# Linear attention, layer norms and a top-one mixture-of-experts feed-forward layer

A Trainium2 kernel in raw Bass, and a series of changes to it. Each change is traced through the code, then its result is given.

The kernel takes 4096 tokens as 32 tiles of 128, in 8 groups of four. For each group the tensor engine forms query projections, numerators and denominators of linear attention, the scalar engine evaluates exponentials and inverses, and the vector engine normalises, adds the residual, computes layer-norm statistics and picks one expert per token. Pool scatters the normalised rows into `sorted_rows`, ordered by expert. A second loop over 39 tiles loads those rows, transposes them, applies the chosen expert's two matmuls with Gelu, adds the residual, normalises, and scatters each row back to its token. Every engine has its own program, and counted semaphores alone order the reuse of PSUM banks and SBUF slots between them.

## The inputs

The reference program's inputs, by name, type and shape:

~~~text
L0_attn_x: float32 [4, 1024, 128]
L0_attn_w_qkv: float32 [128, 384]
L0_attn_proj_matrix: float32 [16, 8, 32]
L0_attn_w_out: float32 [128, 128]
L0_attn_b_out: float32 [128]
L0_ffn_wr: float32 [128, 8]
L0_ffn_br: float32 [8]
L0_ffn_w1: float32 [8, 128, 512]
L0_ffn_b1: float32 [8, 512]
L0_ffn_w2: float32 [8, 512, 128]
L0_ffn_b2: float32 [8, 128]
~~~

## The kernel

This version passes the check below. Parts that the changes do not touch are left out, as marked.

~~~python
from contextlib import ExitStack
import concourse.bass as bass
from concourse import mybir
F32 = mybir.dt.float32
F32R = mybir.dt.float32r
BF16 = mybir.dt.bfloat16
I32 = mybir.dt.int32
ALU = mybir.AluOpType
ACT = mybir.ActivationFunctionType
AX = mybir.AxisListType
ENG = mybir.EngineType
P = 128
LN_EPS = 1e-5
DEN_EPS = 1e-8
def build(nc, x, w_qkv, proj, w_out, b_out, wr, br, w1, b1, w2, b2, out):
    B, N, D = x.shape
    H, HD, F = proj.shape
    E, _, FF = w1.shape
    T = B * N // P
    TB = N // P
    GT = 4
    G = T // GT
    NF = H * F
    C = NF // P
    HC = H // C
    CD = HC * HD
    FC = FF // P
    NT = T + E - 1
    CAP = B * N + P
    RW = D + 4
    NO_TOKEN = 1 << 20
# ... lines 32 to 35 left out
    sorted_rows = nc.dram_tensor("sorted_rows", [E * CAP, RW], F32, kind="Internal").ap()
    ctx = ExitStack()
    with ctx:
        def sb(name, shape, dt=F32):
            return ctx.enter_context(nc.sbuf_tensor(name, shape, dt))
        def sem(name):
            return ctx.enter_context(nc.semaphore(name))
        pair = [ctx.enter_context(nc.psum_tensor(f"pair{i}", [P, 1024], F32)) for i in range(3)]
        bank = [pair[i // 2][:, (i % 2) * 512:(i % 2 + 1) * 512] for i in range(6)]
        bank += [ctx.enter_context(nc.psum_tensor(f"bank{i}", [P, 512], F32)) for i in range(6, 8)]
# ... lines 46 to 70 left out
        WB = 6
        w1_slot = sb("w1_slot", [P, WB, FF])
        WX = FF + D + FC
        w2_sb = sb("w2_sb", [P, E * WX])
        w2_parts = w2_sb[:, :].rearrange("p (e x) -> p e x", e=E)
        b1_rows = sb("b1_rows", [E * FC, P])
        minus_half = sb("minus_half", [P, 6])
        apart = sb("apart", [P, 408])
        region = sb("region", [P, E])
        region_up = sb("region_up", [P, E])
        x_all = sb("x_all", [P, T, D])
        xT_all = sb("xT_all", [P, 2, T * P], F32R)
        KB = 4
        kfeat = sb("kfeat", [P, KB, NF])
        VB = 2 * GT
# ... lines 86 to 90 left out
        QB = 4
        XR = 4
# ... lines 93 to 138 left out
        PR = 8
        PC = 3
        NPF = E * CAP // (P * PR * PC)
        assert NPF * P * PR * PC == E * CAP
        pad_rows = sb("pad_rows", [P, PR, RW])
        XS = 13
        xs = sb("xs", [P, XS, RW])
        xs_more = x_all[:, :, :].rearrange("p t d -> p (t d)")[:, 0:(NT - XS) * RW].rearrange("p (t w) -> p t w", w=RW)
        xsT = sb("xsT", [P, 3, P])
        stats3 = sb("stats3", [P, 6])
        mv3 = sb("mv3", [P, NT, 2])
        ve3 = sb("ve3", [P, NT])
        rstd3 = sb("rstd3", [P, NT])
        ln_eps = sb("ln_eps", [P, 1])
        log3 = sb("log3", [P, 3])
# ... lines 154 to 211 left out
        den_pre = sem("den_pre")
        attn_pre = sem("attn_pre")
        log_ready = sem("log_ready")
        inv_ready = sem("inv_ready")
        newton_ready = sem("newton_ready")
        rden_ready = sem("rden_ready")
        attnT_ready = sem("attnT_ready")
        out_pre = sem("out_pre")
        res_ready = sem("res_ready")
        stats_ready = sem("stats_ready")
        mv_ready = sem("mv_ready")
        ve_ready = sem("ve_ready")
        rstd_ready = sem("rstd_ready")
# ... lines 225 to 261 left out
        TAB_E, TAB_A, TAB_B, TAB_C = 8, 14, 33, 49
        def reach(eng, s, count):
            if not isinstance(count, int) or count > 0:
                eng.wait_ge(s, count)
        def offset(eng, kind, table, t, most, first=TAB_A):
            if t == 0:
                eng.wait_ge(tab_step, first)
            if t == NA:
                eng.wait_ge(tab_step, TAB_B)
            if t == NB:
                eng.wait_ge(tab_step, TAB_C)
            return nc.values_load(table[0:1, t:t + 1], engines=(kind,), min_val=0, max_val=most,
                                  skip_runtime_bounds_check_because="made on the chip from counts that add up")
# ... lines 275 to 279 left out
        HALF = NF // 2
        UT, UB = T // 2, TB // 2
        def pair_sums(u):
            return u - (u + 1) // UB if u > 0 else 0
        def summed(u):
            return u % UB < UB - 1
        kv_spans = [(slice(0, HALF), slice(0, HALF)), (slice(512, 512 + HALF + D + E), slice(HALF, NF + D + E))]
        keys = [pair[i][:, :].rearrange("p (a f) -> p a f", a=2)[:, :, 0:HALF] for i in range(3)]
        values = [pair[i][:, 512 + HALF:512 + HALF + D + E] for i in range(3)]
        kvT_part = [pair[i][:, HALF:512] for i in range(3)]
        kv_bank, xT_bank = bank[6], bank[7]
        def kvT_pair(b):
            return ((b + 1) * TB + 4) % 3 if b < B - 1 else 2
        kexp = qexp
        hT = qfeat[:, 0, 1:4, :]
        q_bank = [bank[7], bank[0], bank[1], bank[2]]
        num_bank, den_bank = bank[3], bank[6]
        o_tiles = pair[2][:, :].rearrange("p (a f) -> p a f", a=2)[:, :, 0:2 * (D + E)].rearrange("p a (i f) -> p a i f", i=2)
        def rank_slots(g):
            return bank[5 if g < G - 3 else 7][:, 384:384 + (GT + 1) * E]
        xs_bank, h_bank, y_bank = [bank[0], bank[5]], [bank[1], bank[2], bank[7]], [bank[3], bank[6], bank[4]]
        TWO_FROM = 8
        THREE_BANKS = TWO_FROM + 2
        def hid(t):
            return h_bank[t % 2] if t < THREE_BANKS else h_bank[(t - THREE_BANKS + 2) % 3]
        def turned(t):
            return xs_bank[0 if t < TWO_FROM + 3 else (t - TWO_FROM) % 2][:, 0:P]
        GA, GB = 4, 6
        NA, NB = [-((E * (P - 1) - g * GT * P) // P) for g in (GA, GB)]
        assert NA < XS < NB < NT and (NT - XS) * RW <= T * D and (NB - XS) * RW <= 2 * GT * D
        BATCHES = [range(0, 6), range(29, 32), range(32, 34), range(34, 37)]
        ROOTS = [range(t, t + 4) for t in range(6, 26, 4)] + [range(26, 29)]
        ROOT_OF = {t: n for n, tiles in enumerate(ROOTS) for t in tiles}
        ROOT_STEPS = 12
        ROOT_FROM = {tiles[-1] + 1 + i: (n, 4 * i) for n, tiles in enumerate(ROOTS) for i in range(ROOT_STEPS // 4)}
        ALONE = BATCHES[-1][-1] + 1
        assert ALONE == NT - 2
        LAST_OF = {tiles[-1]: j for j, tiles in enumerate(BATCHES)}
        BATCH_OF = {t: j for j, tiles in enumerate(BATCHES) for t in tiles}
        LAST_ROWS = len(BATCHES[-1])
        MOST_ROWS = max(len(tiles) for tiles in BATCHES)
        NORMALISED_IN = {s: (s - 6,) for s in range(6, 28)}
        NORMALISED_IN |= {28: (22, 23), 29: (24,), 30: (25,), 31: (26,), 32: (27, 28), 33: (29, 30), 34: (31,), 35: (32, 33)}
        POWER_BEFORE = {27: 1, 30: 2, 34: 3}
        assert MOST_ROWS <= 6
        assert sorted(t for tiles in NORMALISED_IN.values() for t in tiles) == list(range(ALONE - LAST_ROWS))
        assert all(BATCHES[BATCH_OF[t]][-1] <= s if t in BATCH_OF else ROOTS[ROOT_OF[t]][-1] + 3 <= s
                   for s, tiles in NORMALISED_IN.items() for t in tiles)
        def row_slot(t):
            return xs[:, t, :] if t < XS else xs_more[:, t - XS, :]
        block = ctx.enter_context(nc.Block(no_gpsimd_drain=True))
        @block.sync
        def _(sp):
            def load_x(g):
                sp.dma_start(x_all[:, g * GT:(g + 1) * GT, :], x_groups[g]).then_inc(x_loaded[g], 16)
# ... lines 335 to 347 left out
            def prefill(n):
                sp.dma_start(empty_rows[n], pad_rows[:, :, :].rearrange("p r w -> p (r w)").unsqueeze(1).to_broadcast([P, PC, PR * RW])
                             ).then_inc(prefilled, 16)
# ... lines 351 to 358 left out
            def load_rows(t):
                reach(sp, xs_turned, t - XS + 1)
                at = offset(sp, ENG.SP, row_tab, t, E * CAP - P)
                sp.dma_start(row_slot(t), sorted_rows[bass.ds(at, P), :]).then_inc(xs_loaded[t % XS], 16)
# ... lines 363 to 397 left out
        def _(pool):
            g_ = nc.gpsimd
            g_.memset(ones_bf[:, :], 1.0)
            g_.memset(share[:, :], 1.0 / P).then_inc(ones_ready, 1)
            g_.memset(ident[:, :], 1.0).then_inc(zeroed, 1)
            g_.memset(head_mask[:, :], 1.0).then_inc(zeroed, 1)
            g_.memset(mean_of[:, :], 1.0 / D)
            g_.memset(zero[:, :], 0.0)
            g_.memset(minus_one[:, :], -1.0)
            g_.memset(den_eps[:, :], DEN_EPS)
            g_.memset(ln_eps[:, :], LN_EPS)
            pool.wait_ge(zeroed, 2)
            g_.affine_select(out=ident[:, :], in_=ident[:, :], compare_op=ALU.is_equal, fill=0.0, base=0,
                             pattern=[[-1, P]], channel_multiplier=1).then_inc(ident_ready, 1)
            g_.affine_select(out=head_mask[:, :], in_=head_mask[:, :], compare_op=ALU.is_ge, fill=0.0, base=0,
                             pattern=[[-HD, H]], channel_multiplier=1).then_inc(zeroed, 1)
            g_.memset(block_mask[:, :], 1.0).then_inc(zeroed, 1)
            g_.memset(before[:, :], 1.0).then_inc(zeroed, 1)
            pool.wait_ge(zeroed, 3)
            g_.affine_select(out=head_mask[:, :], in_=head_mask[:, :], compare_op=ALU.is_ge, fill=0.0, base=HD - 1,
                             pattern=[[HD, H]], channel_multiplier=-1).then_inc(mask_ready, 1)
            g_.memset(ones_kv[:, :], 1.0)
            g_.memset(onehot[:, :, :], 0.0)
            g_.memset(minus_half[:, :], -0.5)
            g_.memset(same_tile[:, :, :], 1.0).then_inc(zeroed, 1)
            g_.memset(ones_e[:, :], 1.0)
            g_.memset(tiles_end[:, :], 0.0)
            g_.memset(second_end[:, :], float(NA))
            pool.wait_ge(zeroed, 6)
            g_.memset(same_tile[:, :, 0:1], 0.0)
            g_.affine_select(out=before[:, :], in_=before[:, :], compare_op=ALU.is_gt, fill=0.0, base=0,
                             pattern=[[1, P]], channel_multiplier=-1)
            g_.affine_select(out=block_mask[:, :], in_=block_mask[:, :], compare_op=ALU.is_ge, fill=0.0, base=0,
                             pattern=[[0, 2 * C], [-F, HC], [0, HD]], channel_multiplier=1).then_inc(zeroed, 1)
            pool.wait_ge(zeroed, 7)
            g_.affine_select(out=block_mask[:, :], in_=block_mask[:, :], compare_op=ALU.is_ge, fill=0.0, base=F - 1,
                             pattern=[[0, 2 * C], [F, HC], [0, HD]], channel_multiplier=-1)
# ... lines 435 to 437 left out
            g_.iota(region_up[:, :], pattern=[[CAP, E]], base=1 - P, channel_multiplier=0,
                    allow_small_or_imprecise_dtypes=True).then_inc(pool_consts, 1)
            g_.memset(pad_rows[:, :, :], 0.0).then_inc(zeroed, 1)
            pool.wait_ge(zeroed, 8)
            g_.iota(pad_rows[:, :, D:D + 1].bitcast(I32), pattern=[[0, PR], [0, 1]], base=NO_TOKEN, channel_multiplier=0).then_inc(pads_ready, 1)
            g_.memset(x1[:, :, :, :], 0.0).then_inc(zeroed, 1)
            def residual_base(g):
                tiles = slice(g * GT, (g + 1) * GT)
                pool.wait_ge(x_turned, (g + 1) * GT)
                g_.tensor_tensor(x_all[:, tiles, :], x_all[:, tiles, :],
                                 bout_sb[:, :].unsqueeze(1).to_broadcast([P, GT, D]), ALU.add).then_inc(xb_done, 1)
            def score_base(g):
                tiles = slice(g * GT, (g + 1) * GT)
                at = g * GT % VB
                pool.wait_ge(v_ready, (g + 1) * GT)
                pool.wait_ge(wout_ready, 2)
                g_.tensor_tensor(x_score[:, tiles, :], vals[:, at:at + GT, D:D + E],
                                 bout_score[:, :].unsqueeze(1).to_broadcast([P, GT, E]), ALU.add).then_inc(xw_ready, 1)
            def inverse_deviation(g):
                par = g % 2
                pool.wait_ge(ve_ready, g + 1)
                reach(pool, x1_ready, GT * (g - 1))
                g_.tensor_tensor(rstd[:, par, :], var_eps[:, par, :], minus_half[:, 0:GT], ALU.pow).then_inc(rstd_ready, 1)
            def token_numbers(g):
                ring = g % XR
                if g == 0:
                    pool.wait_ge(zeroed, 9)
                if g >= XR:
                    pool.wait_ge(scattered[ring], 16 * GT * (g // XR))
                g_.iota(x1[:, ring, :, D:D + 1].bitcast(I32), pattern=[[P, GT], [0, 1]], base=g * GT * P,
                        channel_multiplier=1).then_inc(number_ready, 1)
            def scatter(g, tiles):
                ring = g % XR
                pool.wait_ge(dest_ready, g + 1)
                pool.wait_ge(number_ready, g + 1)
                if g == 0:
                    pool.wait_ge(prefilled, 16 * NPF)
                for i in tiles:
                    pool.wait_ge(x1_ready, GT * g + i + 1)
                    g_.indirect_dma_start(out=sorted_rows, out_offset=bass.IndirectOffsetOnAxis(ap=dest[:, ring, i:i + 1], axis=0),
                                          in_=x1[:, ring, i, :], in_offset=None).then_inc(scattered[ring], 16)
                    if g >= G - 3 and (i < GT - 1 or g == G - 1):
                        keep_apart()
            def group_step(s):
                if 0 <= s - 4 < G:
                    scatter(s - 4, range(GT))
                if 0 <= s - 2 < G:
                    inverse_deviation(s - 2)
                    token_numbers(s - 2)
            last_token = pool.to_reg(B * N - 1)
            def inverse_deviations(j):
                at = slice(BATCHES[j][0], BATCHES[j][-1] + 1)
                pool.wait_ge(ve3_ready, j + 1)
                g_.tensor_tensor(rstd3[:, at], ve3[:, at], minus_half[:, 0:len(BATCHES[j])], ALU.pow).then_inc(rstd3_ready, 1)
            kept = [0]
            def keep_apart():
                reach(pool, apart_set, kept[0])
                g_.memset(apart[:, :], 0.0).then_inc(apart_set, 1)
                kept[0] += 1
            def store(t):
                pool.wait_ge(y_ready, t + 1)
                g_.indirect_dma_start(out=out_rows, out_offset=bass.IndirectOffsetOnAxis(ap=row_slot(t)[:, D:D + 1].bitcast(I32), axis=0),
                                      in_=row_slot(t)[:, 0:D], in_offset=None, bounds_check=last_token,
                                      oob_is_err=False).then_inc(stored, 16)
                if t < 10:
                    keep_apart()
            def pair_sum(u):
                n = pair_sums(u)
                pool.wait_ge(k_done, 2 * u + 2)
                reach(pool, ksum_added, n - 1)
                at = 2 * u % KB
                g_.tensor_tensor(ksum[:, n % 2, :], kfeat[:, at, :], kfeat[:, at + 1, :], ALU.add).then_inc(ksum_ready, 1)
            for u in range(UT):
                if summed(u):
                    pair_sum(u)
                if u % 2:
                    score_base(u // 2)
            pool.wait_ge(const_in, 16 * 2)
            for g in range(G):
                residual_base(g)
# ... lines 518 to 537 left out
        def _(pe):
            mm = nc.tensor.matmul
            def keep_awake(n):
                for _ in range(n):
                    mm(bank[5][:, :], ones_bf[:, :], share[:, :].to_broadcast([P, 512]), start=True, stop=True)
# ... lines 543 to 551 left out
            def feature_weights(i, out):
                mm(out, wT[:, i, :], proj_diag[:, :, :].rearrange("p h f -> p (h f)"), start=True, stop=True).then_inc(w_feat_pre, 1)
# ... lines 554 to 590 left out
            def add_pair_sum(u):
                n = pair_sums(u)
                pe.wait_ge(ksum_ready, n + 1)
                add_to(1, lambda heads: ones_kv[:, :], ksum[:, n % 2, :], False, False).then_inc(ksum_added, 1)
# ... lines 595 to 611 left out
            def q_chunk(g, k):
                n = g * C + k
                reach(pe, q_done, n - QB + 1)
                if n in (1, 2):
                    pe.wait_ge(k_done, T - 1)
                    pe.wait_ge(v_ready, T - 1)
                mm(q_bank[n % QB][:, :], ones_bf[:, :], share[:, :].to_broadcast([P, 512]), start=True, stop=False)
                product(q_bank[n % QB], wq_part[:, :, k * P:(k + 1) * P], xT_all[:, :, g * 512:(g + 1) * 512],
                        [(slice(0, 512), slice(0, 512))], start=False).then_inc(q_pre, 1)
# ... lines 621 to 644 left out
            def attend_half(g, a, out, done):
                b = g * GT // TB
                for k in range(C):
                    heads = slice(k * CD, (k + 1) * CD)
                    at = (b * 2 + a) * D + k * CD
                    last = mm(out[heads, :], kv_diag[:, at:at + CD], qfeat[:, g % 2, k, :], start=True, stop=True, skip_group_check=True)
                last.then_inc(done, 1)
            def denominators(g):
                pe.wait_ge(q_done, C * (g + 1))
                pe.wait_ge(kv_kept, B)
                reach(pe, newton_ready, g)
                attend_half(g, 1, den_bank, den_pre)
            def numerators(g):
                reach(pe, attnT_ready, g)
                attend_half(g, 0, num_bank, attn_pre)
            def stay_awake(n, out):
                for _ in range(n):
                    mm(out, ones_bf[:, :], share[:, :].to_broadcast([P, 512]), start=True, stop=True)
            def project(g):
                pe.wait_ge(attnT_ready, g + 1)
                reach(pe, res_ready, g)
                reach(pe, mid_ready, g)
                for i in range(GT):
                    last = mm(o_tiles[:, i // 2, i % 2, :], attnT[:, g % 2, i * P:(i + 1) * P], wout_sb[:, :],
                              start=True, stop=True)
                last.then_inc(out_pre, 1)
            def ranks(g):
                pe.wait_ge(onehot_ready, g + 1)
                reach(pe, next_ready, g)
                reach(pe, row_ready, g)
                if g < G - 3:
                    pe.wait_ge(mid_ready, g + 2)
                mm(rank_slots(g), before[:, :], onehot[:, :, :].rearrange("p i e -> p (i e)"), start=True, stop=False)
                for i in range(GT):
                    last = mm(rank_slots(g)[:, (i + 1) * E:(GT + 1) * E], ones_bf[:, :],
                              onehot[:, i:i + 1, :].to_broadcast([P, GT - i, E]), start=False, stop=(i == GT - 1))
                last.then_inc(rank_pre, 1)
            def group_step(s):
                if 0 < s < G:
                    q_chunk(s, 0)
                    q_chunk(s, 1)
                    q_chunk(s, 2)
                if 0 <= s - 2 < G:
                    project(s - 2)
                if 0 <= s - 1 < G:
                    denominators(s - 1)
                    numerators(s - 1)
                if s < G:
                    q_chunk(s, 3)
                if 0 <= s - 3 < G:
                    ranks(s - 3)
            w_at = {}
            def weights_of(t):
                w_at[t] = offset(pe, ENG.PE, w_tab, t, (E - 1) * WX)
                if t == 0:
                    pe.wait_ge(ffn_in, 16 * (FC + 1))
            def turn(t):
                pe.wait_ge(xs_loaded[t % XS], 16 * (t // XS + 1))
                reach(pe, xsT_ready, t if t < TWO_FROM + 3 else t - 1)
                nc.tensor.transpose(turned(t), row_slot(t)[:, 0:D], ident[:, :]).then_inc(xs_turned, 1)
            def up(t):
                pe.wait_ge(xsT_ready, t + 1)
                pe.wait_ge(w1_loaded[t % WB], 16 * (t // WB + 1))
                reach(pe, hT_ready, FC * (t - 1 if t < THREE_BANKS else t - 2))
                if t == THREE_BANKS:
                    pe.wait_ge(row_ready, G)
                    pe.wait_ge(next_ready, G)
                for k in range(FC):
                    last = mm(hid(t)[:, k * P:(k + 1) * P], w1_slot[:, t % WB, k * P:(k + 1) * P], xsT[:, t % 3, :],
                              start=True, stop=True)
                last.then_inc(hid_pre, 1)
            def down(t):
                if t == 0:
                    pe.wait_ge(attnT_ready, G)
                if t == 2:
                    pe.wait_ge(res_ready, G)
                    pe.wait_ge(mid_ready, G)
                reach(pe, yx_ready, t - 2)
                for k in range(FC):
                    pe.wait_ge(hT_ready, FC * t + k + 1)
                    last = mm(y_bank[t % 3][:, 0:D], hT[:, t % 3, k * P:(k + 1) * P],
                              w2_sb[:, bass.ds(w_at[t] + k * D, D)], start=(k == 0), stop=(k == FC - 1))
                last.then_inc(y_pre, 1)
            def tile_step(s):
                if s <= TWO_FROM:
                    turn(s + 2)
                    weights_of(s + 2)
                    up(s + 1)
                if s >= TWO_FROM:
                    if s + 3 < NT:
                        turn(s + 3)
                        weights_of(s + 3)
                    if s + 2 < NT:
                        up(s + 2)
                down(s)
            for s in range(G):
                group_step(s)
            pe.wait_ge(q_done, C * (G - 1) + 2)
            stay_awake(3, bank[0])
            denominators(G - 1)
# ... lines 745 to 777 left out
        def _(act):
            a_ = nc.scalar
            a_.preload_act_table_set("natural_log_exp_and_others")
            act.wait_ge(w_turned, 2)
            a_.copy(wT[:, :, :].rearrange("p a b -> p (a b)"), bank[0][:, 0:2 * P]).then_inc(w_turn_kept, 1)
            act.wait_ge(ident_ready, 1)
            a_.copy(wkv_part[:, 0, NF:NF + D], wqkv_sb[:, 2 * D:3 * D]).then_inc(w_high, 1)
            def high_weights(part, of):
                a_.copy(part[:, 0, 0:NF], of).then_inc(w_high, 1)
            act.wait_ge(w_feat_pre, 1)
            high_weights(wkv_part, bank[2][:, :])
            def keep_xT(g):
                act.wait_ge(x_turned, (g + 1) * GT)
                a_.copy(xT_all[:, 0, g * 512:(g + 1) * 512], xT_bank[:, :]).then_inc(xT_high, 1)
            def exp_keys(t):
# ... lines 793 to 795 left out
                if t % 2:
                    a_.activation(e, keys[t % 3], ACT.Relu, bias=zero[:, :], scale=-1.0).then_inc(k_neg, 1)
                    act.wait_ge(k_neg, t // 2 + 1)
                    a_.activation(kexp[:, t % 3, :], kexp[:, t % 3, :], ACT.Exp, bias=zero[:, :], scale=-1.0).then_inc(k_exp, 1)
                else:
                    a_.activation(e, keys[t % 3], ACT.Exp).then_inc(k_exp, 1)
            def keep_values(t):
                if t >= VB:
                    act.wait_ge(kv_added, t - VB + 1)
                    act.wait_ge(xw_ready, (t - VB) // GT + 1)
                a_.copy(vals[:, t % VB, :], values[t % 3]).then_inc(v_ready, 1)
            def keep_kvT(b):
                act.wait_ge(kv_added, (b + 1) * TB)
                reach(act, kvT_turned, b)
                a_.copy(kvT[:, :], kv_bank[:, 0:2 * P]).then_inc(kvT_kept, 1)
            def exp_q(g, k):
                n = g * C + k
                act.wait_ge(q_pre, n + 1)
                reach(act, q_done, n - QB + 1)
                if n in (0, 2, 3):
                    act.wait_ge(k_done, (T - 2, 0, T - 1, T)[n])
                a_.activation(qexp[:, (n + 2) % QB, :], q_bank[n % QB][:, :], ACT.Exp, bias=minus_one[:, :]).then_inc(q_exp, 1)
            keep_xT(0)
            act.wait_ge(w_feat_pre, 2)
            high_weights(wq_part, bank[5][:, :])
            act.wait_ge(wout_turned, 1)
            a_.copy(woutT[:, :], bank[4][:, 0:P]).then_inc(woutT_ready, 1)
            for u in range(UT + 2):
                if u == UT + 1:
# ... lines 825 to 831 left out
                        keep_values(t)
                if u % 2 == 0 and u // 2 + 1 < G:
                    keep_xT(u // 2 + 1)
            def inverse(g):
                act.wait_ge(den_pre, g + 1)
                reach(act, rden_ready, g - 1)
                a_.activation(den_inv[:, g % 2, :], den_bank[:, :], ACT.Ln, bias=den_eps[:, :]).then_inc(log_ready, 1)
                act.wait_ge(log_ready, g + 1)
                a_.activation(den_inv[:, g % 2, :], den_inv[:, g % 2, :], ACT.Exp, bias=zero[:, :], scale=-1.0).then_inc(inv_ready, 1)
            def layer_norm(g, tiles=range(GT)):
                par = g % 2
                act.wait_ge(shift_ready, g + 1)
                act.wait_ge(number_ready, g + 1)
                for i in tiles:
                    a_.activation(x1[:, g % XR, i, 0:D], res[:, par, i, :], ACT.Identity,
                                  bias=shift[:, par, i:i + 1], scale=rstd[:, par, i:i + 1]).then_inc(x1_ready, 1)
            def group_step(s):
                if 0 < s < G:
                    exp_q(s, 0)
                    exp_q(s, 1)
                if s < G:
                    exp_q(s, 2)
                if 0 <= s - 3 < G:
                    layer_norm(s - 3)
                if 0 <= s - 1 < G:
                    inverse(s - 1)
                if s < G:
                    exp_q(s, 3)
            w_at = {}
            def keep_rows(t):
                act.wait_ge(xs_turned, t + 1)
                reach(act, hid_pre, t - 2)
                a_.copy(xsT[:, t % 3, :], turned(t)).then_inc(xsT_ready, 1)
                w_at[t] = offset(act, ENG.Activation, w_tab, t, (E - 1) * WX)
            def gelu(t):
                if t == 0:
                    act.wait_ge(b1_ready, 1)
                    act.wait_ge(attn_pre, G)
                reach(act, y_pre, t - 2)
                act.wait_ge(hid_pre, t + 1)
                for k in range(FC):
                    a_.activation(hT[:, t % 3, k * P:(k + 1) * P], hid(t)[:, k * P:(k + 1) * P], ACT.Gelu,
                                  bias=w2_sb[:, bass.ds(w_at[t] + (FF + D + k), 1)]).then_inc(hT_ready, 1)
            def tile_step(s):
                if s <= TWO_FROM:
                    keep_rows(s + 2)
                    gelu(s + 1)
                if s >= TWO_FROM:
                    if s + 3 < NT:
                        keep_rows(s + 3)
                    if s + 2 < NT:
                        gelu(s + 2)
            for s in range(G):
                group_step(s)
            inverse(G - 1)
            a_.preload_act_table_set("gelu_and_others")
            keep_rows(0)
            keep_rows(1)
# ... lines 890 to 905 left out
            def inverse_deviation(n, tiles):
                at = slice(tiles[0] - ALONE, tiles[-1] + 1 - ALONE)
                act.wait_ge(mv3_ready, tiles[-1] + 1)
                a_.activation(log3[:, at], mv3[:, tiles[0]:tiles[-1] + 1, 1], ACT.Ln, bias=ln_eps[:, :]).then_inc(log3_ready, 1)
                act.wait_ge(log3_ready, n + 1)
                a_.activation(inv3[:, at], log3[:, at], ACT.Exp, bias=zero[:, :], scale=-0.5).then_inc(inv3_ready, 1)
            inverse_deviation(0, (NT - 2,))
            inverse_deviation(1, (NT - 1,))
        @block.vector
        def _(dve):
# ... lines 916 to 921 left out
            v.tensor_tensor(wkv_part[:, 1, NF:NF + D], wqkv_sb[:, 2 * D:3 * D], wkv_part[:, 0, NF:NF + D].bitcast(F32),
                            ALU.subtract).then_inc(w_low, 1)
            def low_weights(part, of):
                v.tensor_tensor(part[:, 1, 0:NF], of, part[:, 0, 0:NF].bitcast(F32), ALU.subtract).then_inc(w_low, 1)
            dve.wait_ge(w_high, 2)
            low_weights(wkv_part, bank[2][:, :])
# ... lines 928 to 956 left out
            def keep_kv(b):
                dve.wait_ge(kvT_turned, b + 1)
                v.tensor_tensor(kv_diag[:, b * 2 * D:(b + 1) * 2 * D], kvT_part[kvT_pair(b)], block_mask[:, :],
                                ALU.mult).then_inc(kv_kept, 1)
# ... lines 961 to 963 left out
            dve.wait_ge(b1_turned, 1)
            v.tensor_copy(w2_parts[:, :, FF + D:WX], bank[6][:, 0:E * FC].rearrange("p (e c) -> p e c", e=E)).then_inc(b1_ready, 1)
            dve.wait_ge(wout_pre, 1)
            v.tensor_copy(wout_sb[:, D:D + E], bank[4][:, P:P + E]).then_inc(wout_ready, 1)
            v.tensor_copy(bout_score[:, :], bank[4][:, P + E:P + 2 * E]).then_inc(wout_ready, 1)
            dve.wait_ge(pool_consts, 1)
            dve.wait_ge(const_in, 16 * 2)
# ... lines 971 to 976 left out
            def q_features(g, k):
                n = g * C + k
                dve.wait_ge(q_exp, n + 1)
                reach(dve, attn_pre, g - 1)
                v.scalar_tensor_tensor(qfeat[:, g % 2, k, :], q_bank[n % QB][:, :], 1.0, qexp[:, (n + 2) % QB, :],
                                       ALU.max, ALU.min).then_inc(q_done, 1)
            q_features(0, 0)
            q_features(0, 1)
            keep_kv(B - 1)
            def newton_first(g):
                dve.wait_ge(inv_ready, g + 1)
                v.scalar_tensor_tensor(newton[:, :], den_bank[:, :], DEN_EPS, den_inv[:, g % 2, :],
                                       ALU.add, ALU.mult).then_inc(newton_ready, 1)
            def newton_second(g):
                dve.wait_ge(newton_ready, g + 1)
                v.scalar_tensor_tensor(newton[:, :], newton[:, :], 2.0, den_inv[:, g % 2, :],
                                       ALU.subtract, ALU.mult).then_inc(rden_ready, 1)
            def normalise(g):
                dve.wait_ge(rden_ready, g + 1)
                dve.wait_ge(attn_pre, g + 1)
                reach(dve, out_pre, g - 1)
                v.scalar_tensor_tensor(attnT[:, g % 2, :], num_bank[:, :], -1.0, newton[:, :],
                                       ALU.mult, ALU.mult).then_inc(attnT_ready, 1)
            def add_x(g):
                dve.wait_ge(out_pre, g + 1)
                dve.wait_ge(xb_done, g + 1)
                reach(dve, x1_ready, GT * (g - 1))
                v.tensor_tensor(res[:, g % 2, :, :].rearrange("p (a i) d -> p a i d", a=2), o_tiles[:, :, :, 0:D],
                                x_all[:, g * GT:(g + 1) * GT, :].rearrange("p (a i) d -> p a i d", a=2), ALU.add).then_inc(res_ready, 1)
# ... lines 1006 to 1010 left out
            def statistics(g, i):
                dve.wait_ge(res_ready, g + 1)
                v.bn_stats(stats[:, i, :], res[:, g % 2, i, :]).then_inc(stats_ready, 1)
            def moments(g, i):
                dve.wait_ge(stats_ready, GT * g + i + 1)
                v.bn_aggr(mean_var[:, g % 2, i, :], stats[:, i, :]).then_inc(mv_ready, 1)
            def add_epsilon(g):
                dve.wait_ge(mv_ready, GT * (g + 1))
                v.tensor_scalar(var_eps[:, g % 2, :], mean_var[:, g % 2, :, 1], LN_EPS, None, ALU.add).then_inc(ve_ready, 1)
            def shift_of(g):
                par = g % 2
                dve.wait_ge(rstd_ready, g + 1)
                reach(dve, x1_ready, GT * (g - 1))
                v.scalar_tensor_tensor(shift[:, par, :], mean_var[:, par, :, 0], -1.0, rstd[:, par, :],
                                       ALU.mult, ALU.mult).then_inc(shift_ready, 1)
            def scale_scores(g):
                par = g % 2
                dve.wait_ge(rstd_ready, g + 1)
                dve.wait_ge(mid_ready, g + 1)
                v.tensor_tensor(scaled[:, :, :], mid_score[:, par, :, :], rstd[:, par, :].unsqueeze(2).to_broadcast([P, GT, E]),
                                ALU.mult).then_inc(scaled_ready, 1)
            def bias_scores(g):
                dve.wait_ge(scaled_ready, g + 1)
                v.tensor_tensor(score[:, :, :], scaled[:, :, :],
                                br_sb[:, :].unsqueeze(1).to_broadcast([P, GT, E]), ALU.add).then_inc(score_ready, 1)
            def best_score(g):
                dve.wait_ge(score_ready, g + 1)
                v.tensor_reduce(top[:, :], score[:, :, :], AX.X, ALU.max).then_inc(top_ready, 1)
            def is_best(g):
                dve.wait_ge(top_ready, g + 1)
                v.tensor_tensor(is_top[:, :, :], score[:, :, :], top[:, :].unsqueeze(2).to_broadcast([P, GT, E]),
                                ALU.is_equal).then_inc(is_top_ready, 1)
# ... lines 1043 to 1052 left out
            def counts(g):
                return rank_slots(g).rearrange("p (i e) -> p i e", e=E)
            def row_numbers(g):
                dve.wait_ge(rank_pre, g + 1)
                reach(dve, next_ready, g)
                v.tensor_tensor(row_of[:, :, :], counts(g)[:, 0:GT, :], next_row[:, :].unsqueeze(1).to_broadcast([P, GT, E]),
                                ALU.add).then_inc(row_ready, 1)
            def next_rows(g):
                dve.wait_ge(row_ready, g + 1)
                v.tensor_tensor(next_row[:, :], counts(g)[:, GT, :], next_row[:, :], ALU.add).then_inc(next_ready, 1)
            def pick_rows(g):
                v.tensor_tensor(row_pick[:, :, :], row_of[:, :, :], onehot[:, 0:GT, :], ALU.mult).then_inc(pick_ready, 1)
            def rows(g):
                ring = g % XR
                dve.wait_ge(pick_ready, g + 1)
                if g >= XR:
                    dve.wait_ge(scattered[ring], 16 * GT * (g // XR))
                with nc.allow_low_precision(reason="row numbers are exact integers"):
                    v.tensor_reduce(dest[:, ring, :], row_pick[:, :, :], AX.X, ALU.add).then_inc(dest_ready, 1)
            def group_step(s):
                attn, route = 0 <= s - 2 < G, 0 <= s - 3 < G
                if attn:
                    newton_first(s - 2)
                if s > 3:
                    rows(s - 4)
                if attn:
                    newton_second(s - 2)
                if route:
                    scale_scores(s - 3)
                if attn:
                    normalise(s - 2)
                if route:
                    shift_of(s - 3)
                if s:
                    q_features(s - 1, 3)
                if route:
                    bias_scores(s - 3)
                if s:
                    q_features(s, 0)
                if route:
                    best_score(s - 3)
                if s:
                    q_features(s, 1)
                if route:
                    is_best(s - 3)
                q_features(s, 2)
                if route:
                    count_best(s - 3)
                if attn:
                    add_x(s - 2)
                if route:
                    choose(s - 3)
                if attn:
                    add_x_score(s - 2)
                    for i in range(GT):
                        statistics(s - 2, i)
                    for i in range(GT):
                        moments(s - 2, i)
                if route:
                    row_numbers(s - 3)
                if attn:
                    add_epsilon(s - 2)
                if route:
                    next_rows(s - 3)
                    pick_rows(s - 3)
# ... lines 1118 to 1123 left out
            def used_rows(start):
                tab().tensor_tensor(used_i[:, :], next_row[0:1, :], start[0:1, :], ALU.subtract).then_inc(tab_step, 1)
            def used_tiles():
                tab().tensor_scalar(tiles_i[:, :], used_i[:, :], P.bit_length() - 1, None, ALU.arith_shift_right).then_inc(tab_step, 1)
            def tiles_as_floats():
                tab().tensor_copy(tiles_f[:, :], tiles_i[:, :]).then_inc(tab_step, 1)
            def ends_passed(ends, tiles, n):
                tab().tensor_tensor(past[:, tiles, :], tile_no[:, tiles].unsqueeze(2).to_broadcast([1, n, E - 1]),
                                    ends[:, 1:E].unsqueeze(1).to_broadcast([1, n, E - 1]), ALU.is_ge).then_inc(tab_step, 1)
            def experts_of(tiles):
                tab().tensor_reduce(t_expert[:, tiles], past[:, tiles, :], AX.X, ALU.add).then_inc(tab_step, 1)
            def jumps_of(tiles, n):
                tab().tensor_tensor(past_jump[:, tiles, :], past[:, tiles, :],
                                    jump[:, :].unsqueeze(1).to_broadcast([1, n, E - 1]), ALU.mult).then_inc(tab_step, 1)
            def sum_jumps(tiles):
                tab().tensor_reduce(t_jump[:, tiles], past_jump[:, tiles, :], AX.X, ALU.add).then_inc(tab_step, 1)
            def first_weights_of(tiles):
                tab().tensor_scalar(e_tab[:, tiles], t_expert[:, tiles], float(FF), None, ALU.mult).then_inc(tab_step, 1)
            def offsets_of(tiles):
                tab().tensor_scalar(w_tab[:, tiles], t_expert[:, tiles], float(WX), None, ALU.mult).then_inc(tab_step, 1)
            w_at = {}
            def add_bias(t):
                row = row_slot(t)[:, 0:D]
                dve.wait_ge(xs_turned, t + 1)
                v.tensor_tensor(row, row, w2_sb[:, bass.ds(w_at[t] + FF, D)], ALU.add).then_inc(xb3_ready, 1)
            def add_row(t):
                row = row_slot(t)[:, 0:D]
                dve.wait_ge(xb3_ready, t + 1)
                dve.wait_ge(y_pre, t + 1)
                v.tensor_tensor(row, y_bank[t % 3][:, 0:D], row, ALU.add).then_inc(yx_ready, 1)
            def row_statistics(t):
                dve.wait_ge(yx_ready, t + 1)
                v.bn_stats(stats3[:, :], row_slot(t)[:, 0:D]).then_inc(stats3_ready, 1)
            def row_moments(t):
                dve.wait_ge(stats3_ready, t + 1)
                v.bn_aggr(mv3[:, t, :], stats3[:, :]).then_inc(mv3_ready, 1)
# ... lines 1160 to 1186 left out
            def normalise_tile(t):
# ... lines 1188 to 1190 left out
                else:
                    dve.wait_ge(rstd3_ready, BATCH_OF[t] + 1)
                v.tensor_scalar(row, row, mv3[:, t, 0:1], rstd3[:, t:t + 1], ALU.subtract, ALU.mult).then_inc(y_ready, 1)
            def normalise_tiles(s):
                for t in NORMALISED_IN.get(s, ()):
                    normalise_tile(t)
            def weights_of(t):
                if t == 0:
                    dve.wait_ge(ffn_in, 16 * (FC + 1))
                if t < NT:
                    w_at[t] = offset(dve, ENG.DVE, w_tab, t, (E - 1) * WX)
            def root_at(s, i):
                if s in ROOT_FROM:
                    n, j = ROOT_FROM[s]
                    root(n, j + i)
            def tile_step(s):
                weights_of(s + 2)
                add_row(s)
                root_at(s, 0)
                add_bias(s + 1)
                root_at(s, 1)
                row_statistics(s)
                root_at(s, 2)
                row_moments(s)
                root_at(s, 3)
                if s in LAST_OF:
                    add_row_epsilon(s)
                normalise_tiles(s)
# ... lines 1219 to 1459 left out
_INS = ['L0_attn_x', 'L0_attn_w_qkv', 'L0_attn_proj_matrix', 'L0_attn_w_out', 'L0_attn_b_out', 'L0_ffn_wr',
        'L0_ffn_br', 'L0_ffn_w1', 'L0_ffn_b1', 'L0_ffn_w2', 'L0_ffn_b2']
_OUTS = [((4, 1024, 128), 'float32')]
def kernel(**inputs):
# ... lines 1464 to 1469 left out
    for name in _INS:
        a = _np.ascontiguousarray(inputs[name])
        arrays[f"in_{name}_dram"] = a
        args.append(nc.dram_tensor(f"in_{name}_dram", a.shape, _mybir.dt.from_np(a.dtype), kind="ExternalInput").ap())
    for i, (shape, dtype) in enumerate(_OUTS):
        dt = _mybir.dt.from_np(_np.dtype(dtype))
        args.append(nc.dram_tensor(f"out_{i}_dram", shape, dt, kind="ExternalOutput").ap())
# ... lines 1477 to 1481 left out
~~~

## The check

Each version is built for the chip and then run in the instruction-level simulator with its race detector on. The run must end, and the outputs must be finite and agree with the reference within bounds. A version can fail by a data race (a PSUM bank conflict among them), a semaphore race, a deadlock, NaN or inf, wrong values, a read of memory that it has not written, or a refusal by the build. The simulator fills memory that was never written with NaN and refuses most reads of bytes that still belong to an earlier tile.

## Change 1, to the kernel above

This one passes the check and is taken as given; a later change starts from it.

~~~diff
--- before.py
+++ after.py
@@ -144,7 +144,7 @@
         XS = 13
         xs = sb("xs", [P, XS, RW])
         xs_more = x_all[:, :, :].rearrange("p t d -> p (t d)")[:, 0:(NT - XS) * RW].rearrange("p (t w) -> p t w", w=RW)
-        xsT = sb("xsT", [P, 3, P])
+        xsT = sb("xsT", [P, 2, P])
         stats3 = sb("stats3", [P, 6])
         mv3 = sb("mv3", [P, NT, 2])
         ve3 = sb("ve3", [P, NT])
@@ -291,19 +291,13 @@
         def kvT_pair(b):
             return ((b + 1) * TB + 4) % 3 if b < B - 1 else 2
         kexp = qexp
-        hT = qfeat[:, 0, 1:4, :]
+        hT = qfeat[:, 0, 2:4, :]
         q_bank = [bank[7], bank[0], bank[1], bank[2]]
         num_bank, den_bank = bank[3], bank[6]
         o_tiles = pair[2][:, :].rearrange("p (a f) -> p a f", a=2)[:, :, 0:2 * (D + E)].rearrange("p a (i f) -> p a i f", i=2)
         def rank_slots(g):
             return bank[5 if g < G - 3 else 7][:, 384:384 + (GT + 1) * E]
-        xs_bank, h_bank, y_bank = [bank[0], bank[5]], [bank[1], bank[2], bank[7]], [bank[3], bank[6], bank[4]]
-        TWO_FROM = 8
-        THREE_BANKS = TWO_FROM + 2
-        def hid(t):
-            return h_bank[t % 2] if t < THREE_BANKS else h_bank[(t - THREE_BANKS + 2) % 3]
-        def turned(t):
-            return xs_bank[0 if t < TWO_FROM + 3 else (t - TWO_FROM) % 2][:, 0:P]
+        xs_bank, h_bank, y_bank = bank[0], [bank[1], bank[2]], [bank[3], bank[6], bank[4], bank[5]]
         GA, GB = 4, 6
         NA, NB = [-((E * (P - 1) - g * GT * P) // P) for g in (GA, GB)]
         assert NA < XS < NB < NT and (NT - XS) * RW <= T * D and (NB - XS) * RW <= 2 * GT * D
@@ -700,17 +694,14 @@
                     pe.wait_ge(ffn_in, 16 * (FC + 1))
             def turn(t):
                 pe.wait_ge(xs_loaded[t % XS], 16 * (t // XS + 1))
-                reach(pe, xsT_ready, t if t < TWO_FROM + 3 else t - 1)
-                nc.tensor.transpose(turned(t), row_slot(t)[:, 0:D], ident[:, :]).then_inc(xs_turned, 1)
+                reach(pe, xsT_ready, t)
+                nc.tensor.transpose(xs_bank[:, 0:P], row_slot(t)[:, 0:D], ident[:, :]).then_inc(xs_turned, 1)
             def up(t):
                 pe.wait_ge(xsT_ready, t + 1)
                 pe.wait_ge(w1_loaded[t % WB], 16 * (t // WB + 1))
-                reach(pe, hT_ready, FC * (t - 1 if t < THREE_BANKS else t - 2))
-                if t == THREE_BANKS:
-                    pe.wait_ge(row_ready, G)
-                    pe.wait_ge(next_ready, G)
+                reach(pe, hT_ready, FC * (t - 1))
                 for k in range(FC):
-                    last = mm(hid(t)[:, k * P:(k + 1) * P], w1_slot[:, t % WB, k * P:(k + 1) * P], xsT[:, t % 3, :],
+                    last = mm(h_bank[t % 2][:, k * P:(k + 1) * P], w1_slot[:, t % WB, k * P:(k + 1) * P], xsT[:, t % 2, :],
                               start=True, stop=True)
                 last.then_inc(hid_pre, 1)
             def down(t):
@@ -719,23 +710,18 @@
                 if t == 2:
                     pe.wait_ge(res_ready, G)
                     pe.wait_ge(mid_ready, G)
-                reach(pe, yx_ready, t - 2)
+                reach(pe, yx_ready, t - 3)
                 for k in range(FC):
                     pe.wait_ge(hT_ready, FC * t + k + 1)
-                    last = mm(y_bank[t % 3][:, 0:D], hT[:, t % 3, k * P:(k + 1) * P],
+                    last = mm(y_bank[t % 4][:, 0:D], hT[:, t % 2, k * P:(k + 1) * P],
                               w2_sb[:, bass.ds(w_at[t] + k * D, D)], start=(k == 0), stop=(k == FC - 1))
                 last.then_inc(y_pre, 1)
             def tile_step(s):
-                if s <= TWO_FROM:
+                if s + 2 < NT:
                     turn(s + 2)
                     weights_of(s + 2)
+                if s + 1 < NT:
                     up(s + 1)
-                if s >= TWO_FROM:
-                    if s + 3 < NT:
-                        turn(s + 3)
-                        weights_of(s + 3)
-                    if s + 2 < NT:
-                        up(s + 2)
                 down(s)
             for s in range(G):
                 group_step(s)
@@ -860,27 +846,23 @@
             w_at = {}
             def keep_rows(t):
                 act.wait_ge(xs_turned, t + 1)
-                reach(act, hid_pre, t - 2)
-                a_.copy(xsT[:, t % 3, :], turned(t)).then_inc(xsT_ready, 1)
+                reach(act, hid_pre, t - 1)
+                a_.copy(xsT[:, t % 2, :], xs_bank[:, 0:P]).then_inc(xsT_ready, 1)
                 w_at[t] = offset(act, ENG.Activation, w_tab, t, (E - 1) * WX)
             def gelu(t):
                 if t == 0:
                     act.wait_ge(b1_ready, 1)
                     act.wait_ge(attn_pre, G)
-                reach(act, y_pre, t - 2)
+                reach(act, y_pre, t - 1)
                 act.wait_ge(hid_pre, t + 1)
                 for k in range(FC):
-                    a_.activation(hT[:, t % 3, k * P:(k + 1) * P], hid(t)[:, k * P:(k + 1) * P], ACT.Gelu,
+                    a_.activation(hT[:, t % 2, k * P:(k + 1) * P], h_bank[t % 2][:, k * P:(k + 1) * P], ACT.Gelu,
                                   bias=w2_sb[:, bass.ds(w_at[t] + (FF + D + k), 1)]).then_inc(hT_ready, 1)
             def tile_step(s):
-                if s <= TWO_FROM:
+                if s + 2 < NT:
                     keep_rows(s + 2)
+                if s + 1 < NT:
                     gelu(s + 1)
-                if s >= TWO_FROM:
-                    if s + 3 < NT:
-                        keep_rows(s + 3)
-                    if s + 2 < NT:
-                        gelu(s + 2)
             for s in range(G):
                 group_step(s)
             inverse(G - 1)
@@ -1150,7 +1132,7 @@
                 row = row_slot(t)[:, 0:D]
                 dve.wait_ge(xb3_ready, t + 1)
                 dve.wait_ge(y_pre, t + 1)
-                v.tensor_tensor(row, y_bank[t % 3][:, 0:D], row, ALU.add).then_inc(yx_ready, 1)
+                v.tensor_tensor(row, y_bank[t % 4][:, 0:D], row, ALU.add).then_inc(yx_ready, 1)
             def row_statistics(t):
                 dve.wait_ge(yx_ready, t + 1)
                 v.bn_stats(stats3[:, :], row_slot(t)[:, 0:D]).then_inc(stats3_ready, 1)
~~~

## Change 2, on top of change 1

This one passes the check and is taken as given; some later changes start from it.

~~~diff
--- before.py
+++ after.py
@@ -75,6 +75,7 @@
         w2_parts = w2_sb[:, :].rearrange("p (e x) -> p e x", e=E)
         b1_rows = sb("b1_rows", [E * FC, P])
         minus_half = sb("minus_half", [P, 6])
+        num_sb = sb("num_sb", [P, 512])
         apart = sb("apart", [P, 408])
         region = sb("region", [P, E])
         region_up = sb("region_up", [P, E])
@@ -215,6 +216,7 @@
         inv_ready = sem("inv_ready")
         newton_ready = sem("newton_ready")
         rden_ready = sem("rden_ready")
+        num_kept = sem("num_kept")
         attnT_ready = sem("attnT_ready")
         out_pre = sem("out_pre")
         res_ready = sem("res_ready")
@@ -298,6 +300,7 @@
         def rank_slots(g):
             return bank[5 if g < G - 3 else 7][:, 384:384 + (GT + 1) * E]
         xs_bank, h_bank, y_bank = bank[0], [bank[1], bank[2]], [bank[3], bank[6], bank[4], bank[5]]
+        POOL_GROUPS = G - 3
         GA, GB = 4, 6
         NA, NB = [-((E * (P - 1) - g * GT * P) // P) for g in (GA, GB)]
         assert NA < XS < NB < NT and (NT - XS) * RW <= T * D and (NB - XS) * RW <= 2 * GT * D
@@ -405,7 +408,8 @@
                              pattern=[[-1, P]], channel_multiplier=1).then_inc(ident_ready, 1)
             g_.affine_select(out=head_mask[:, :], in_=head_mask[:, :], compare_op=ALU.is_ge, fill=0.0, base=0,
                              pattern=[[-HD, H]], channel_multiplier=1).then_inc(zeroed, 1)
-            g_.memset(block_mask[:, :], 1.0).then_inc(zeroed, 1)
+            g_.memset(block_mask[:, 0:D], -1.0)
+            g_.memset(block_mask[:, D:2 * D], 1.0).then_inc(zeroed, 1)
             g_.memset(before[:, :], 1.0).then_inc(zeroed, 1)
             pool.wait_ge(zeroed, 3)
             g_.affine_select(out=head_mask[:, :], in_=head_mask[:, :], compare_op=ALU.is_ge, fill=0.0, base=HD - 1,
@@ -452,6 +456,10 @@
                 pool.wait_ge(ve_ready, g + 1)
                 reach(pool, x1_ready, GT * (g - 1))
                 g_.tensor_tensor(rstd[:, par, :], var_eps[:, par, :], minus_half[:, 0:GT], ALU.pow).then_inc(rstd_ready, 1)
+            def numerators_times_inverse(g):
+                pool.wait_ge(inv_ready, g + 1)
+                pool.wait_ge(num_kept, g + 1)
+                g_.tensor_tensor(num_sb[:, :], num_sb[:, :], den_inv[:, g % 2, :], ALU.mult).then_inc(rden_ready, 1)
             def token_numbers(g):
                 ring = g % XR
                 if g == 0:
@@ -473,6 +481,8 @@
                     if g >= G - 3 and (i < GT - 1 or g == G - 1):
                         keep_apart()
             def group_step(s):
+                if 0 <= s - 2 < POOL_GROUPS:
+                    numerators_times_inverse(s - 2)
                 if 0 <= s - 4 < G:
                     scatter(s - 4, range(GT))
                 if 0 <= s - 2 < G:
@@ -678,12 +688,14 @@
                     q_chunk(s, 0)
                     q_chunk(s, 1)
                     q_chunk(s, 2)
+                if 0 <= s - 2 < POOL_GROUPS:
+                    q_chunk(s, 3)
                 if 0 <= s - 2 < G:
                     project(s - 2)
                 if 0 <= s - 1 < G:
                     denominators(s - 1)
                     numerators(s - 1)
-                if s < G:
+                if s < G and not 0 <= s - 2 < POOL_GROUPS:
                     q_chunk(s, 3)
                 if 0 <= s - 3 < G:
                     ranks(s - 3)
@@ -821,9 +833,14 @@
             def inverse(g):
                 act.wait_ge(den_pre, g + 1)
                 reach(act, rden_ready, g - 1)
+                reach(act, newton_ready, g - 1)
                 a_.activation(den_inv[:, g % 2, :], den_bank[:, :], ACT.Ln, bias=den_eps[:, :]).then_inc(log_ready, 1)
                 act.wait_ge(log_ready, g + 1)
                 a_.activation(den_inv[:, g % 2, :], den_inv[:, g % 2, :], ACT.Exp, bias=zero[:, :], scale=-1.0).then_inc(inv_ready, 1)
+            def keep_numerators(g):
+                act.wait_ge(attn_pre, g + 1)
+                reach(act, attnT_ready, g)
+                a_.copy(num_sb[:, :], num_bank[:, :]).then_inc(num_kept, 1)
             def layer_norm(g, tiles=range(GT)):
                 par = g % 2
                 act.wait_ge(shift_ready, g + 1)
@@ -841,6 +858,8 @@
                     layer_norm(s - 3)
                 if 0 <= s - 1 < G:
                     inverse(s - 1)
+                if 0 <= s - 1 < POOL_GROUPS:
+                    keep_numerators(s - 1)
                 if s < G:
                     exp_q(s, 3)
             w_at = {}
@@ -977,8 +996,13 @@
                 dve.wait_ge(rden_ready, g + 1)
                 dve.wait_ge(attn_pre, g + 1)
                 reach(dve, out_pre, g - 1)
-                v.scalar_tensor_tensor(attnT[:, g % 2, :], num_bank[:, :], -1.0, newton[:, :],
-                                       ALU.mult, ALU.mult).then_inc(attnT_ready, 1)
+                if g < POOL_GROUPS:
+                    dve.wait_ge(newton_ready, g + 1)
+                    v.scalar_tensor_tensor(attnT[:, g % 2, :], newton[:, :], 2.0, num_sb[:, :],
+                                           ALU.subtract, ALU.mult).then_inc(attnT_ready, 1)
+                else:
+                    v.scalar_tensor_tensor(attnT[:, g % 2, :], num_bank[:, :], 1.0, newton[:, :],
+                                           ALU.mult, ALU.mult).then_inc(attnT_ready, 1)
             def add_x(g):
                 dve.wait_ge(out_pre, g + 1)
                 dve.wait_ge(xb_done, g + 1)
@@ -1057,13 +1081,8 @@
                     newton_first(s - 2)
                 if s > 3:
                     rows(s - 4)
-                if attn:
-                    newton_second(s - 2)
                 if route:
                     scale_scores(s - 3)
-                if attn:
-                    normalise(s - 2)
-                if route:
                     shift_of(s - 3)
                 if s:
                     q_features(s - 1, 3)
@@ -1071,6 +1090,8 @@
                     bias_scores(s - 3)
                 if s:
                     q_features(s, 0)
+                if attn:
+                    normalise(s - 2)
                 if route:
                     best_score(s - 3)
                 if s:
~~~

## Change 3, on top of change 2

~~~diff
--- before.py
+++ after.py
@@ -659,7 +659,9 @@
                 reach(pe, newton_ready, g)
                 attend_half(g, 1, den_bank, den_pre)
             def numerators(g):
-                reach(pe, attnT_ready, g)
+                if g > POOL_GROUPS:
+                    pe.wait_ge(attnT_ready, g)
+                reach(pe, num_kept, min(g, POOL_GROUPS))
                 attend_half(g, 0, num_bank, attn_pre)
             def stay_awake(n, out):
                 for _ in range(n):
@@ -688,14 +690,12 @@
                     q_chunk(s, 0)
                     q_chunk(s, 1)
                     q_chunk(s, 2)
-                if 0 <= s - 2 < POOL_GROUPS:
-                    q_chunk(s, 3)
                 if 0 <= s - 2 < G:
                     project(s - 2)
                 if 0 <= s - 1 < G:
                     denominators(s - 1)
                     numerators(s - 1)
-                if s < G and not 0 <= s - 2 < POOL_GROUPS:
+                if s < G:
                     q_chunk(s, 3)
                 if 0 <= s - 3 < G:
                     ranks(s - 3)
~~~

The change lets `numerators` wait on `num_kept` in place of `attnT_ready` up to group `POOL_GROUPS`, and puts `q_chunk(s, 3)` back after `numerators` in every step. Two things are to be checked: whether `num_bank` has been read by its last reader before each `numerators` overwrites it, and whether the new tensor-engine order forms no cycle with the waits of `exp_q`, `keep_numerators` and `normalise`.

For groups 0 to 4 the reader of `num_bank` is `keep_numerators(g)`, which raises `num_kept` to g + 1; `normalise(g)` takes `num_sb` there. From group 5 on, `normalise(g)` reads `num_bank` itself and raises `attnT_ready` to g + 1. `numerators(g)` for g = 1 to 5 waits for `num_kept` at g, the copy of group g - 1. `numerators(6)` and `numerators(7)` wait for `attnT_ready` at 6 and 7, which are `normalise(5)` and `normalise(6)`. Five increments meet a highest count of 5, and each overwrite follows its reader.

In tensor steps 2 to 6, `project(s - 2)` awaits `normalise(s - 2)`. That sits in vector step s behind `q_features(s - 1, 3)` and `q_features(s, 0)`, whose `q_chunk` calls are already issued. Its `rden_ready` comes from Pool, behind `keep_numerators(s - 2)` of scalar step s - 1, which needs `numerators(s - 2)` and `normalise(s - 3)`, one step older.

On the scalar engine `keep_numerators(s - 1)` precedes `exp_q(s, 3)`, just as `numerators(s - 1)` precedes `q_chunk(s, 3)`. `q_features(s, 3)` belongs to vector step s + 1. Every wait points backwards. Step 7 already had this order.

Verdict: it passes the check.

Result: the version passed the check.

## Change 4, on top of change 2

~~~diff
--- before.py
+++ after.py
@@ -659,7 +659,9 @@
                 reach(pe, newton_ready, g)
                 attend_half(g, 1, den_bank, den_pre)
             def numerators(g):
-                reach(pe, attnT_ready, g)
+                if g > POOL_GROUPS:
+                    pe.wait_ge(attnT_ready, g)
+                reach(pe, num_kept, min(g, POOL_GROUPS))
                 attend_half(g, 0, num_bank, attn_pre)
             def stay_awake(n, out):
                 for _ in range(n):
@@ -1081,8 +1083,13 @@
                     newton_first(s - 2)
                 if s > 3:
                     rows(s - 4)
+                if attn:
+                    newton_second(s - 2)
                 if route:
                     scale_scores(s - 3)
+                if attn:
+                    normalise(s - 2)
+                if route:
                     shift_of(s - 3)
                 if s:
                     q_features(s - 1, 3)
@@ -1090,8 +1097,6 @@
                     bias_scores(s - 3)
                 if s:
                     q_features(s, 0)
-                if attn:
-                    normalise(s - 2)
                 if route:
                     best_score(s - 3)
                 if s:
~~~

The change lets `numerators` wait on `num_kept` up to group `POOL_GROUPS`, calls `newton_second` in the vector `group_step`, and moves `normalise` ahead of `shift_of`. Two things are to be checked: whether `newton` holds the value that `normalise` expects in each of its two branches, and whether `rden_ready` at `g + 1` means that the operands of group `g` are complete.

`newton_first(g)` writes the denominator times `den_inv` into `newton`, and `newton_second(g)` overwrites it with `newton` minus 2, times `den_inv`. For g < 5, `normalise` subtracts 2 from `newton` and multiplies by `num_sb`, so it expects the first value; its other branch expects the second. `newton_second(s - 2)` now runs before `normalise(s - 2)` wherever `attn` holds, so the first branch subtracts 2 from a finished, negated inverse. That value is wrong, but it shows only when outputs are compared after the run.

`rden_ready` has two writers for group 0: `newton_second(0)` on the vector engine and `numerators_times_inverse(0)` on Pool. `normalise(0)` waits for 1. The vector increment follows `inv_ready` through `newton_first(0)`; Pool's follows `inv_ready` and `num_kept`; neither waits for the other, so either can bring the count to 1.

When the vector one comes first, the wait passes while Pool has yet to finish multiplying `num_sb`. The waits left, `attn_pre` and `newton_ready` at 1, are not raised by Pool, so `num_sb` can be read unmultiplied on a chip too. This ambiguous wait in vector step 2 is met before any output is compared.

Verdict: it fails with a semaphore race.

Result: the version failed with a semaphore race.

~~~text
SemaphoreRace: DVE (I-6148) waits for semaphore $168 rden_ready >= 1, which can be met by Pool (I-908) (incremented it to 1) and also by DVE (I-6145) (incremented it to 2): on hardware the wait may pass after either.
~~~

## Change 5, to the kernel above

~~~diff
--- before.py
+++ after.py
@@ -726,16 +726,11 @@
                               w2_sb[:, bass.ds(w_at[t] + k * D, D)], start=(k == 0), stop=(k == FC - 1))
                 last.then_inc(y_pre, 1)
             def tile_step(s):
-                if s <= TWO_FROM:
+                if s + 2 < NT:
                     turn(s + 2)
                     weights_of(s + 2)
+                if s + 1 < NT:
                     up(s + 1)
-                if s >= TWO_FROM:
-                    if s + 3 < NT:
-                        turn(s + 3)
-                        weights_of(s + 3)
-                    if s + 2 < NT:
-                        up(s + 2)
                 down(s)
             for s in range(G):
                 group_step(s)
~~~

The change makes the tensor engine's `tile_step` issue `turn(s + 2)` and `up(s + 1)` at every step where those tiles lie below `NT`, while the other engines and the bank functions stay as they were. Two things are to be checked: whether its waits form no cycle with the scalar engine's `keep_rows(s + 3)` and `gelu(s + 2)`, and whether the counts in `turn` and `up` still protect the banks chosen by `turned` and `hid`.

For s of 9 or more, scalar step s holds `keep_rows(s + 3)`, awaiting `turn(s + 3)`, and `gelu(s + 2)`, awaiting `up(s + 2)`. Both now sit in tensor step s + 1. Ahead of them is `down(s)`, which needs `gelu(s)` and `add_row(s - 3)`. `turn(s + 3)` needs `keep_rows(s + 1)`, and `up(s + 2)` needs `keep_rows(s + 2)`. All these scalar calls belong to scalar step s - 1 or earlier. At the switch, scalar step 8 runs `keep_rows(10)` and `gelu(9)` on tensor step 8, then `keep_rows(11)` and `gelu(10)` on tensor step 9, whose `up(10)` needs `keep_rows(10)`. Tensor step s + 1 and scalar step s alternate, and no circle closes.

The counts stand inside `turn` and `up`, so they move with the calls. Through t = 10 `turned` gives `bank[0]`, and `xsT_ready` t covers `keep_rows(t - 1)`. From t = 11 two banks alternate, and t - 1 covers `keep_rows(t - 2)`. Below t = 10 `FC * (t - 1)` covers `gelu(t - 2)` on two banks. `up(11)` takes `bank[1]`, last read by `gelu(8)`, under `FC * 9`; `up(12)` takes `bank[2]` after `gelu(9)`, `up(13)` `bank[7]` after `gelu(10)`.

Verdict: it passes the check.

Result: the version passed the check.
